# A change to a kernel

A Trainium2 kernel in raw Bass. Each change is traced through the code before it is run; then its result is given, and at the end why.

## The inputs

The reference program's inputs, by name, type and shape:

~~~text
x: float32 [3125, 256]
src: int32 [50000]
dst: int32 [50000]
edge_attr_16: float32 [50000, 16]
edge_type_3: int32 [50000]
node_type_6: int32 [3125]
L0_gnn_Wk: float32 [6, 256, 256]
L0_gnn_bk: float32 [6, 256]
L0_gnn_Wq: float32 [6, 256, 256]
L0_gnn_bq: float32 [6, 256]
L0_gnn_Wv: float32 [6, 256, 256]
L0_gnn_bv: float32 [6, 256]
L0_gnn_relation_pri: float32 [3, 8]
L0_gnn_Wa: float32 [3, 32, 32]
L0_gnn_Wm: float32 [3, 32, 32]
L0_gnn_ln_g: float32 [256]
L0_gnn_ln_b: float32 [256]
L0_mix_Wqkv: float32 [768, 256]
L0_mix_ln1_g: float32 [256]
L0_mix_ln1_b: float32 [256]
L0_mix_W1: float32 [256, 256]
L0_mix_b1: float32 [256]
L0_mix_W2: float32 [256, 256]
L0_mix_b2: float32 [256]
L0_mix_ln2_g: float32 [256]
L0_mix_ln2_b: float32 [256]
L0_ffn_attention_mask: float32 [8, 1, 1, 128]
L0_ffn_wr: float32 [256, 1]
L0_ffn_br: float32 [1]
L0_ffn_w1: float32 [256, 1024]
L0_ffn_b1: float32 [1024]
L0_ffn_w2: float32 [1024, 256]
L0_ffn_b2: float32 [256]
~~~

## The kernel

This version passes the check below. Parts that the changes do not touch are left out, as marked.

~~~python
from contextlib import ExitStack
import numpy as np
import concourse.bass as bass
import concourse.mybir as mybir
F32 = mybir.dt.float32
I32 = mybir.dt.int32
BF16 = mybir.dt.bfloat16
ALU = mybir.AluOpType
ACT = mybir.ActivationFunctionType
AX = mybir.AxisListType.X
ds = bass.ds
P = 128
N, D = 3125, 256
C = D // P
H, DK = 8, 32
NTY, ETY = 6, 3
TH = ETY * H
NT = -(-N // P)
NP = NT * P
LAST = N - (NT - 1) * P
NS = (N + NTY * (P - 1)) // P
E = 50000
EG = 4
BT = 2 * EG
NB = -(-E // (P * BT))
# ... lines 26 to 33 stand in the diff
KW = WN * ETY
NPASS = -(-N // (2 * WN))
ERAW = -(-ET // P)
UN, CG = 6, 3
MIX_PARTS = [(t, min(2, NT - t)) for t in range(0, NT, 2)]
HP = P // 2
SEARCH_AT = 6
SEARCH_STEPS = 4 + NT + 4
SELECT_STEPS = 1 + C + 1 + 4
NU = -(-NG // UN)
NCK = -(-NG // CG)
RW = 2 * WN
CR = CG * RW
HALF_AT = 5
H_OF = (2 * (HALF_AT + 1) * UN, NHG - 2 * (HALF_AT + 1) * UN)
H_AT = (0, H_OF[0])
HW = max(H_OF)
EARLY = 5
EARLY_AT = HALF_AT + 3
STATS_AT = (13, 14, 15)
T_AT = 1
W_AT = T_AT + NHG
W_HALF = W_AT + H_OF[0] * WN
AR = W_AT + NHG * WN
GR, XR = 8, 6
F = 4 * D
FJ = F // P
KSEL = max(1, int(0.5 * N)) - 1
EPS_LN, EPS_ATTN = 1e-5, 1e-6
BIG = -3.0e38
EMPTY = -1.0e30
BITS, ROUNDS = 4, 8
GT, NQ, COUNT_AT = 2, 2, 28
TURNS = 7, 8
FS = FJ // NQ
NPER = -(-NT // GT)
def build(nc, a, out):
    def scratch(name, shape, dt=F32):
        return nc.dram_tensor(name, shape, dt, kind="Internal").ap()
    kv_d = scratch("kv_scratch", (NP + NS * P, 2 * D))
    q_d = scratch("q_scratch", (NP + NS * P, ETY * D))
    xn_d = scratch("xn_scratch", (NP, D))
    mix_d = scratch("mix_scratch", (NP, D))
    agg_d = scratch("agg_scratch", (AR, D))
    v_d = scratch("edge_v_scratch", (NB, P, BT * D))
    key_d = scratch("key_scratch", (ET, P), BF16)
    x_d = a["x"]
    q_rows = q_d.rearrange("n (t d) -> (n t) d", d=D)
    with ExitStack() as ctx:
        def sb(name, shape, dt=F32):
            return ctx.enter_context(nc.sbuf_tensor(name, shape, dt))
        class Arena:
            def __init__(self, name, size):
                self.t, self.size, self.at = sb(name, [P, size]), size, 0
            def reset(self, at=0):
                self.at = at
            def take(self, *shape):
                n = int(np.prod(shape))
                v = self.t[:, self.at:self.at + n]
                self.at += n
                assert self.at <= self.size, self.at
                if len(shape) == 2:
                    return v.rearrange("p (a b) -> p a b", b=shape[1])
                if len(shape) == 3:
                    return v.rearrange("p (a b c) -> p a b c", b=shape[1], c=shape[2])
                if len(shape) == 4:
                    return v.rearrange("p (a b c d) -> p a b c d", b=shape[1], c=shape[2], d=shape[3])
                return v
# ... lines 102 to 104 left out
        wmix = sb("wmix", [P, 4 * C * D])
        wqT, w1T, w2T = (wmix[:, i * C * D:(i + 1) * C * D].rearrange("p (c o) -> p c o", c=C) for i in range(3))
# ... lines 107 to 137 left out
        big = Arena("big", NG * C * 2 * KW + RING_BIG * EG * 2 * D)
        edge = Arena("edge", 7808)
# ... lines 140 to 172 left out
        tiles_f = big.take(NTY)
        start_f = big.take(NTY + 1)
        pos_f = big.take(NT)
        tile_i, lane_i = big.take(NT).bitcast(I32), big.take(NT).bitcast(I32)
        tile_f, lane_f = big.take(NT), big.take(NT)
        pad_f, slot_f, empty_f = (big.take(NS) for _ in range(3))
        stats = big.take(NT, 6)
        mv_all = big.take(NT, 2)
        var_all = big.take(NT)
        rstd_all = big.take(NT)
        slot_ty = big.take(NS)
        slot_tyi = big.take(NS).bitcast(I32)
        from_i = big.take(NS).bitcast(I32)
        to_i = big.take(NS).bitcast(I32)
        xs_at = big.at
        xs = big.take(2, D)
        xT_s = big.take(2, D)
        kmin = big.take(2, D)
        kexp = big.take(2, D)
        kf = big.take(2, D)
        state = edge.take(C, D + 1)
        stateT = edge.take(C, C * P)
        nmr_all = edge.take(NT)
        xg = edge.take(2, D)
        xgT = edge.take(2, D)
        wq = edge.take(2, C * D)
        qT = edge.take(2, C * P)
        mix_end = big.at
        big.reset(mix_at)
        qmin = big.take(2, D)
        qexp = big.take(2, D)
        qf = big.take(2, D)
        tx = big.take(2, D)
        xh = big.take(2, D)
        x1T = big.take(3, D)
        hT = big.take(2, D)
        assert big.at <= rel_end
        big.reset(xs_at)
        x2m = big.take(2, D)
        mo = big.take(2, D)
        den = big.take(2, H)
        sts, mvs, rss = big.take(4, 6), big.take(4, 2), big.take(4, 2)
        nmr = big.take(2)
        x1g = big.take(3, D)
        assert big.at <= mix_end
        tab_at = edge.at
        lane_of = edge.take(NT, P // 2).rearrange("p a b -> p (a b)").bitcast(BF16).rearrange("p (t m) -> p t m", m=P)
        slot_of_node = edge.take(NT, NS).rearrange("p a b -> p (a b)").bitcast(BF16).rearrange("p (t m) -> p t m", m=2 * NS)
        in_tile = edge.take(NT, NS)
        edge.reset(tab_at)
        tab_kv = edge.take(2, 2 * D)
        tab_q = edge.take(2, ETY * D)
        xr = edge.take(2, D)
        edge.reset()
        big.reset()
# ... lines 228 to 234 stand in the diff
        oneh = edge.take(RING, 2, P)
        qwin = edge.take(QRING, D)
        s3 = edge.take(2, (BT + 1) * TH)
        ex = edge.take(2, BT * TH)
        mx = edge.take(2, P)
        ysum = edge.take(D)
        neg_key = edge.take(ET)
        iota_m, iota_mi = edge.take(64), edge.take(64).bitcast(I32)
        gap = edge.take(4, 64)
        edge.reset()
        big.reset()
        fb_s = big.take(ET, H)
        fb_s3 = big.take(ET, TH)
        fb_qi = big.take(ET).bitcast(I32)
        fb_idx = big.take(BT).bitcast(I32)
        fb_idq = big.take(BT).bitcast(I32)
        big.reset(kv_at + 2 * EG * 2 * D)
        fb_q = big.take(BT, D)
        fb_f = big.take(ET)
        fb_in = big.take(ET)
        big.reset(kv_at + 4 * EG * 2 * D)
        fb_w = big.take(ET, H)
        fb_acc = big.take(C, KW + 1)
        fb_iota = big.take(KW + 1)
        fb_off = big.take(1)
        fb_m = big.take(TH)
        fb_mT = big.take(1)
        big.reset(kv_at)
        fb_v = big.take(BT, D)
        fb_oh = big.take(BT, KW + 1)
        rows_c = edge.take(NT, D)
        selT = edge.take(C, ETY, P)
        sel96 = edge.take(TH)
        mneg = edge.take(1)
        fexp = edge.take(NB)
        fz = edge.take(NB)
        ftot = edge.take(2)
        fac = edge.take(NB)
        base_p = edge.take(2, 2)
        slot_p, in_p, tail_f = (edge.take(2) for _ in range(3))
        node_f, last_f, cnt_f, is_head, no_row = (edge.take(NT) for _ in range(5))
        last_i, cnt_i = (edge.take(NT).bitcast(I32) for _ in range(2))
        junk = edge.take(NHG)
        edge.reset()
        big.reset(kv_at)
        fw1 = big.take(C, F)
        fw2 = big.take(FJ, D)
# ... lines 282 to 288 stand in the diff
        base_f = vecs["L0_mix_b2"][:, 0:NHG + 1]
        heads, tails, total = wqT, w1T, w2T
        big.reset()
        cols_c = big.take(C, NP)
        ga, xn = big.take(GR, D), big.take(GR, D)
        gb = big.take(3, D)
        x3 = big.take(XR, D)
        xo2 = big.take(D)
        sm3, mv3, rs3 = big.take(3, 6), big.take(3, 2), big.take(3, 2)
        sm4, mv4, rs4 = big.take(3, 6), big.take(3, 2), big.take(3, 2)
        fh = big.take(2, FJ, GT * P)
        tri3 = big.take(P)
        limit, room = big.take(1), big.take(1)
        digits_i, cand_i, bits_i = (big.take(15).bitcast(I32) for _ in range(3))
        flip_i, top_i, digit_i, theta_i = (big.take(1).bitcast(I32) for _ in range(4))
        reach = big.take(15, NT)
        counts, enough = big.take(15), big.take(15)
        marks = big.take(2, NT)
        ahead = big.take(NT)
        run = [big.take(NT) for _ in range(2)]
        assert big.at <= kv_at
        psum = ctx.enter_context(nc.psum_tensor("ps", [P, 8 * 512], F32))
        ps = [psum[:, i * 512:(i + 1) * 512] for i in range(8)]
        hslot = [psum[:, i * 1024:(i + 1) * 1024] for i in range(2)]
        stage_sems, stage_no, settled = [], [0], [None]
        def sem(name):
            stage_sems.append(nc.alloc_semaphore(name=f"s{stage_no[0]}_{name}"))
            return stage_sems[-1]
        def pair(name):
            return [sem(f"{name}0"), sem(f"{name}1")]
        def new_stage():
            if stage_sems:
                nc.clear_and_free_semaphores(stage_sems)
                nc.all_engine_barrier()
            stage_sems.clear()
            stage_no[0] += 1
            settled[0] = sem("settled")
        def settle(eng):
            eng.sem_inc(settled[0], 1)
        class Tile:
            def __init__(self, i, k, n):
                self.i, self.k, self.n, self.t = i, k, n, 2 * i + k
            def at(self, d):
                j = self.k + d
                v = Tile(self.i + j // 2, j % 2, self.n)
                return None if isinstance(v.t, int) and not 0 <= v.t < self.n else v
        def flat(n, body, more=0):
            for t in range(n + more):
                body(Tile(t // 2, t % 2, n))
        def seen(eng, event, tile, unit=1):
            if tile is not None and isinstance(event, list):
                eng.wait_ge(event[tile.k], unit * (tile.i + 1))
            elif tile is not None:
                eng.wait_ge(event, tile.t + 1)
        def seen_all(eng, event, n, unit=1):
            seen(eng, event, Tile((n - 1) // 2, (n - 1) % 2, n), unit)
# ... lines 345 to 360 left out
        def at_least(eng, event, count):
            if count > 0:
                eng.wait_ge(event, count)
# ... lines 364 to 412 left out
        with nc.Block() as block:
            @block.sync
            def _(sp):
# ... lines 416 to 454 left out
                for g in range(P // DK):
                    sp.dma_start(bd_a[g * DK:(g + 1) * DK, 0, :, g % 2 * DK:(g % 2 + 1) * DK],
                                 a["gnn_WaT"].rearrange("t k d -> k t d")).then_inc(s_bd, 16)
                    sp.dma_start(bd_m[g * DK:(g + 1) * DK, :, g * DK:(g + 1) * DK],
# ... lines 459 to 499 left out
            def _(pool):
# ... lines 501 to 525 left out
                for v, pat in ((hmask[:, 0:P].rearrange("p (g m) -> p g m", m=DK), [[-DK, 4], [0, DK]]),
                               (hmask[:, P:P + 4], [[-DK, 4]])):
                    c(pool.affine_select(out=v, in_=v, compare_op=ALU.is_ge, fill=0.0, base=0, pattern=pat,
                                         channel_multiplier=1))
                    c(pool.affine_select(out=v, in_=v, compare_op=ALU.is_ge, fill=0.0, base=DK - 1,
# ... lines 531 to 608 left out
            def _(act):
# ... lines 610 to 627 left out
                for t in range(NT):
                    front(t + 1)
                    act.wait_ge(k_ps, t + 1)
                    at_least(act, exp_done, t - 1)
                    act.activation(kmin[:, t % 2, :], ps[2 + t % 2][:, 0:D], ACT.Relu, scale=-1.0).then_inc(min_done, 1)
                    at_least(act, kf_done, t - 1)
# ... lines 634 to 721 left out
            def _(pe):
# ... lines 723 to 729 left out
                def front(t):
# ... lines 731 to 733 left out
                    at_least(pe, cols_done, t - 1)
# ... lines 735 to 746 left out
                def turn_edges(j, turn):
                    pe.wait_ge(s_rawf, 1)
                    at_least(pe, s_edge, turn)
# ... lines 750 to 755 left out
                for t in range(NT):
# ... lines 757 to 759 left out
                    at_least(pe, kf_done, t - 1)
# ... lines 761 to 918 left out
            def _(dve):
# ... lines 920 to 1027 left out
                def scaled_blocks():
                    dve.wait_ge(s_bias, 16 * N_BIAS)
                    dve.wait_ge(s_bd, 16 * (P // DK) * 2)
# ... lines 1031 to 1033 left out
                    c(dve.tensor_scalar(pri[:, :], pri[:, :], float(1.0 / np.sqrt(DK).astype(np.float32)), None, ALU.mult))
                    for ch in (1, 0):
                        for hf in range(2):
                            r = slice(hf * HP, (hf + 1) * HP)
                            h = 4 * ch + 2 * hf
                            c(dve.tensor_tensor(bd_a[r, ch, :, :].rearrange("p t (h d) -> p t h d", d=DK),
                                                bd_a[r, 0, :, :].rearrange("p t (h d) -> p t h d", d=DK),
                                                pri[r, :].rearrange("p (t h d) -> p t h d", t=ETY, d=1)
                                                [:, :, h:h + 2, :].to_broadcast([HP, ETY, 2, DK]), ALU.mult))
# ... lines 1043 to 1046 left out
                for t in range(NT):
                    at_least(dve, acc_done, t - 1)
# ... lines 1049 to 1145 left out
                def attend(t):
# ... lines 1147 to 1154 left out
                    cm(dve.tensor_tensor(tx[:, t.k, :].rearrange("p (c h d) -> p c h d", c=C, d=DK),
                                         t3d[:, :, 0:P].rearrange("p c (h d) -> p c h d", d=DK),
                                         den[:, t.k, :].rearrange("p (c h d) -> p c h d", c=C, d=1).to_broadcast([P, C, 4, DK]),
# ... lines 1158 to 1194 left out
            got = [sem(f"rows_in{k}") for k in range(RING)]
            qin = [sem(f"q_window_in{k}") for k in range(QRING)]
            kin = [sem(f"key_rows_in{k}") for k in range(KRING)]
            ab, oh, oc, qd, pr, sc, ms, yd, ye, ud, ue = (sem(n) for n in (
# ... lines 1199 to 1213 left out
            mB_ps = ps[1][:, P:P + TH]
            z_ps = ps[1][0:4 * TH, 160:160 + NB]
            sum_ps = ps[2][:, 0:2 * P]
            own_ps = {NG - 3: ps[4][:, 0:2 * P], NG - 2: ps[5][:, 0:2 * P], NG - 1: ps[6][:, 0:2 * P]}
            own_rows = {NG - 3: dist, NG - 2: ohT[:, 1, :], NG - 1: ohT[:, 0, :]}
            def sums_of(g):
                return own_ps[g] if g in own_ps else sum_ps
            def rows_of_sums(g):
                return own_rows[g] if g in own_rows else ysum
            scr = ps[3][:, 0:2 * BT * H].rearrange("p (u k) -> p u k", u=2)
            wgt = ps[3][:, 2 * BT * H:4 * BT * H].rearrange("p (u k) -> p u k", u=2)
            qr_ps = [psum[:, (4 + 2 * u) * 512:(6 + 2 * u) * 512] for u in range(2)]
            fac_ps = [ps[7][:, 0:ETY * NB], ps[0][:, 0:ETY * NB]]
            def in_range(g):
                return 0 <= g < NG
            def passes_of(eng):
                return eng.value_load(npass_i[0:1, 0:1], min_val=1, max_val=NPASS)
            @block.sync
            def _(sp):
                def q_window(g):
                    s, u = g % QRING, g // QRING
                    at_least(sp, qd, g - QRING + 1)
                    for hg in range(2):
                        at = sp.value_load(base_q[0:1, 2 * g + hg:2 * g + hg + 1], min_val=0, max_val=ETY * (NP - KW // ETY - 1))
                        sp.dma_start(qwin[64 * hg:64 * hg + 64, s, :], q_rows[ds(at, 64), :]).then_inc(qin[s], 16)
                def keys(b):
                    if not in_range(2 * b):
                        return
                    s = b % KRING
                    at_least(sp, ab, 2 * (b - KRING) + 2)
                    rows_b = key_d[BT * b:BT * (b + 1), :].rearrange("(u h k) c -> h u (k c)", u=2, h=2)
                    for hg in range(2):
                        sp.dma_start(keyr[64 * hg:64 * hg + 64, s, :, :], rows_b[hg:hg + 1, :, :].to_broadcast([64, 2, 2 * P])
                                     ).then_inc(kin[s], 16)
                sp.wait_ge(s_end, 2)
                keys(0)
                q_window(0)
                q_window(1)
                keys(1)
                for b in range(1, NB):
                    keys(b + 1)
                    q_window(2 * b)
                    q_window(2 * b + 1)
                n = passes_of(sp)
                with sp.If(n > 1):
                    sp.wait_ge(fb_d, 16 * (NB + 1))
                    sp.wait_ge(fb_p, 1)
                    with sp.Fori(0, NPASS) as r:
                        for hg in range(2):
                            with sp.Fori(0, NB) as b:
                                sp.wait_ge(fb_k, (2 * r + hg) * NB + b + 1)
                                settle(sp)
                                sp.dma_start(fb_v.rearrange("p k d -> p (k d)"),
                                             v_d[ds(b, 1), :, :].rearrange("b p d -> p (b d)")).then_inc(fb_h, 16)
            @block.gpsimd
# ... lines 1269 to 1275 stand in the diff
                                                bass.IndirectOffsetOnAxis(ap=src_i[:, e:e + 1], axis=0)).then_inc(got[s], 16)
                pool.iota(tail_i[:, :], pattern=[[H_AT[1] * WN, 2]], base=W_AT, channel_multiplier=WN)
                pool.iota(node_i3[:, :], pattern=[[P, NT]], base=0, channel_multiplier=1)
                pool.wait_ge(s_end, 1)
                rows_of(0)
                rows_of(1)
                pool.wait_ge(s_end, 2)
                pool.iota(iota_mi, pattern=[[1, 64]], base=0, channel_multiplier=0).then_inc(s_ni, 1)
                for g in range(2, NG):
                    rows_of(g)
                c = Chain(pool, pd)
                pool.wait_ge(yd, NG - RING)
                pool.sem_clear(range(table_sems[0].num, table_sems[-1].num + 1))
                pool.sem_inc(s_fresh, 1)
                c(pool.memset(selT, 0.0))
                for ch in range(C):
                    v = selT[:, ch, :, :].rearrange("p t (g d) -> p t g d", d=DK)
                    c(pool.affine_select(out=v, in_=v, compare_op=ALU.not_equal, fill=1.0, base=-4 * ch,
                                         pattern=[[-H, ETY], [-1, 4], [0, DK]], channel_multiplier=1))
                c(pool.memset(sel96, 0.0))
                for q in range(4):
                    c(pool.affine_select(out=sel96, in_=sel96, compare_op=ALU.not_equal, fill=1.0, base=-TH * q,
                                         pattern=[[-1, TH]], channel_multiplier=1))
                assert c.n == SELECT_STEPS
                n = passes_of(pool)
                with pool.If(n > 1):
                    pool.wait_ge(fb_a, 1)
                    pool.iota(base_i[:, :], pattern=[[WN, NHG]], base=0, channel_multiplier=0)
                    pool.iota(fb_acc.bitcast(I32).rearrange("p a b -> p (a b)")[:, 0:KW + 1], pattern=[[1, KW + 1]], base=0,
                              channel_multiplier=0).then_inc(fb_v3, 1)
                    with pool.Fori(0, NB) as b:
                        pool.wait_ge(fb_c, b + 1)
                        pool.wait_ge(fb_d, 16 * (b + 1))
                        settle(pool)
                        pool.tensor_copy(fb_idx, src_i[:, ds(b * BT, BT)]).then_inc(fb_l, 1)
                        pool.tensor_copy(fb_idq, fb_qi[:, ds(b * BT, BT)]).then_inc(fb_l, 1)
                        pool.wait_ge(fb_l, 2 * b + 2)
                        settle(pool)
                        for k in range(BT):
                            pool.indirect_dma_start(kv[:, k // EG, k % EG, :], None, kv_d[0:N, :],
                                                    bass.IndirectOffsetOnAxis(ap=fb_idx[:, k:k + 1], axis=0)
                                                    ).then_inc(fb_b, 16)
                            pool.indirect_dma_start(fb_q[:, k, :], None, q_rows[0:N * ETY, :],
                                                    bass.IndirectOffsetOnAxis(ap=fb_idq[:, k:k + 1], axis=0)
                                                    ).then_inc(fb_b, 16)
                    pool.iota(tail_i[:, :], pattern=[[H_AT[1] * WN, 2]], base=W_AT, channel_multiplier=WN)
                    pool.iota(node_i3[:, :], pattern=[[P, NT]], base=0, channel_multiplier=1).then_inc(fb_v3, 1)
            @block.scalar
            def _(act):
                def distances(g):
                    if not in_range(g):
                        return
                    b = g // 2
                    act.wait_ge(kin[b % KRING], 32 * (b // KRING + 1))
                    at_least(act, oh, g)
                    act.activation(dist, keyr[:, b % KRING, g % 2, :], ACT.Abs, bias=iota_n[:, :]).then_inc(ab, 1)
                    at_least(act, qd, g - 1)
                    act.wait_ge(ab, g + 1)
                    act.activation(ohT[:, g % 2, :], dist, ACT.Relu, bias=ones[:, 0:1], scale=-1.0).then_inc(oh, 1)
                def onehots(g):
# ... lines 1336 to 1340 left out
                    at_least(act, oc, g)
                    for hg in range(2):
                        for k in range(2):
                            e = EG * g + 2 * hg + k
                            ins = act.activation(gap[:, 2 * k + hg, :], iota_m, ACT.Abs, bias=neg_key[:, e:e + 1])
                    ins.then_inc(gp, 1)
                    at_least(act, yd, g - RING + 1)
                    act.wait_ge(gp, g + 1)
                    act.activation(oneh[:, g % RING, :, :].rearrange("p k m -> p (k m)"), gap.rearrange("p a m -> p (a m)"),
                                   ACT.Relu, bias=ones[:, 0:1], scale=-1.0).then_inc(oc, 1)
                def exponentials(b):
                    if not in_range(2 * b):
                        return
                    act.wait_ge(sbt, b + 1)
                    at_least(act, zz, b - 1)
                    at_least(act, ws, b - 1)
                    act.activation(ex[:, b % 2, :], s3[:, b % 2, 0:BT * TH], ACT.Exp).then_inc(exd, 1)
                def keep_rows(g):
                    if not in_range(g):
                        return
                    act.wait_ge(yd, g + 1)
                    if g in own_rows:
                        act.wait_ge(oh, NG)
                        act.wait_ge(qd, NG)
                    act.activation(rows_of_sums(g), sums_of(g), ACT.Copy).then_inc(ye, 1)
                def keep_sums(g):
                    if not in_range(g):
                        return
                    act.wait_ge(ud, g + 1)
                    act.activation(ustore[:, g, :, :].rearrange("p c (g k) -> p c g k", g=2),
                                   sums_of(g).rearrange("p (c g k) -> p c g k", c=C, g=2)[:, :, :, 0:KW], ACT.Copy
                                   ).then_inc(ue, 1)
                act.wait_ge(s_end, 2)
                distances(0)
                for b in range(-1, NB - 1):
                    keep_sums(2 * b - 4)
                    if b >= 0:
                        distances(2 * b + 2)
                    keep_rows(2 * b - 3)
                    exponentials(b - 1)
                    onehots(2 * b)
                    keep_sums(2 * b - 3)
                    distances(2 * b + 3)
                    keep_rows(2 * b - 2)
                    onehots(2 * b + 1)
                keep_sums(NG - 6)
                keep_rows(NG - 5)
                exponentials(NB - 2)
                onehots(NG - 2)
                keep_sums(NG - 5)
                onehots(NG - 1)
                exponentials(NB - 1)
                def factors_exp(k):
                    act.wait_ge(mr, NB + k)
                    act.activation(fexp[0:TH, :], mall[0:TH, :], ACT.Exp, bias=mneg[0:TH, :]).then_inc(exd, 1)
                def spread_factors(k, ch):
                    act.wait_ge(mB, NB + C * (k - 1) + ch + 1)
                    act.activation(fsp[:, ch, :, :].rearrange("p t (b u) -> p (t b) u", u=2),
                                   fac_ps[ch].rearrange("p (a u) -> p a u", u=1).to_broadcast([P, ETY * NB, 2]),
                                   ACT.Copy).then_inc(s_zk, 1)
                factors_exp(1)
                keep_rows(NG - 4)
                keep_rows(NG - 3)
                act.wait_ge(zz, NB)
                act.activation(zsb[0:4 * TH, :], z_ps, ACT.Copy).then_inc(s_zk, 1)
                keep_rows(NG - 2)
# ... lines 1407 to 1413 stand in the diff
                keep_sums(NG - 1)
                n = passes_of(act)
                with act.If(n > 1):
                    act.wait_ge(s_zk, 1)
                    act.sem_inc(fb_d, 16)
                    with act.Fori(0, NB) as b:
                        act.wait_ge(fb_b, 16 * 2 * BT * (b + 1))
                        settle(act)
                        act.dma_start(v_d[ds(b, 1), :, :].rearrange("b p (k d) -> p (b k) d", d=D),
                                      kv[:, 0:2, :, :].rearrange("p s k d -> p (s k) d")[:, :, D:2 * D]).then_inc(fb_d, 16)
                    act.wait_ge(fb_f1, 2)
                    act.activation(fb_s3, fb_s3, ACT.Exp).then_inc(fb_n, 1)
                    factors_exp(2)
                    for ch in range(C):
                        spread_factors(2, ch)
            @block.tensor
            def _(pe):
                def target_rows(g):
                    if not in_range(g):
                        return
                    s = g % QRING
                    pe.wait_ge(oh, g + 1)
                    pe.wait_ge(qin[s], 32 * (g // QRING + 1))
                    at_least(pe, pr, g - 1)
                    for k in range(2):
                        for hg in range(2):
                            ins = pe.matmul(qr_ps[g % 2][:, (2 * hg + k) * D:(2 * hg + k + 1) * D],
                                            ohT[64 * hg:64 * hg + 64, g % 2, k * P:(k + 1) * P],
                                            qwin[64 * hg:64 * hg + 64, s, :], start=True, stop=True)
                    ins.then_inc(qd, 1)
                def window_sums(g):
                    if not in_range(g):
                        return
                    pe.wait_ge(ms, g + 1)
                    pe.wait_ge(oc, g + 1)
                    if g in own_ps:
                        pe.wait_ge(pr, NG)
                    else:
                        at_least(pe, ue, g)
                    s = g % RING
# ... lines 1454 to 1460 stand in the diff
                        return
                    pe.wait_ge(ye, g + 1)
                    for ch in range(C):
                        ins = pe.transpose(sums_of(g)[:, ch * P:(ch + 1) * P], rows_of_sums(g)[:, ch * P:(ch + 1) * P],
                                           ident[:, :])
                    ins.then_inc(ud, 1)
                def totals(b):
                    if not in_range(2 * b):
                        return
                    pe.wait_ge(exd, b + 1)
                    for u in range(2):
                        ins = pe.matmul(z_ps[:, b:b + 1], ex[:, b % 2, u * 4 * TH:(u + 1) * 4 * TH], ones[:, 0:1],
                                        start=(u == 0), stop=(u == 1))
                    ins.then_inc(zz, 1)
                def turn_maxima(b):
                    if not in_range(2 * b):
                        return
                    pe.wait_ge(mxd, b + 1)
                    at_least(pe, mr, b)
                    pe.transpose(ps[1][:, 0:P], mx[:, b % 2, :], ident[:, :]).then_inc(mT, 1)
                def spread_maxima(b):
                    if not in_range(2 * b):
                        return
                    pe.wait_ge(mr, b + 1)
                    at_least(pe, sbt, b)
                    pe.matmul(mB_ps, mall[0:TH, b:b + 1].to_broadcast([TH, P]), ident[0:TH, 0:TH],
                              start=True, stop=True).then_inc(mB, 1)
                def turn_bases(k):
                    pe.wait_ge(s_ed, 1 + k)
                    for part in range(2):
                        for o in range(2):
                            ins = pe.matmul(ps[0][0:HW, 2 * o + part:2 * o + part + 1],
                                            base_f[0:1, H_AT[part] + o:H_AT[part] + o + HW], ones[0:1, 0:1], start=True, stop=True)
                    ins.then_inc(s_baseT, 1)
                pe.wait_ge(s_end, 2)
                pe.wait_ge(s_ed, 1)
                for b in range(-1, NB - 1):
                    if b == SEARCH_AT - 2:
                        turn_bases(1)
                    target_rows(2 * b + 1)
                    turn_sums(2 * b - 4)
                    turn_maxima(b - 1)
                    window_sums(2 * b - 3)
                    spread_maxima(b - 1)
                    turn_sums(2 * b - 3)
                    totals(b - 1)
                    target_rows(2 * b + 2)
                    window_sums(2 * b - 2)
                target_rows(NG - 1)
                turn_sums(NG - 6)
                turn_maxima(NB - 2)
                window_sums(NG - 5)
                spread_maxima(NB - 2)
                turn_sums(NG - 5)
                totals(NB - 2)
                turn_maxima(NB - 1)
# ... lines 1517 to 1540 left out
                with pe.If(n > 1):
# ... lines 1542 to 1549 left out
                    with pe.Fori(0, NPASS) as r:
                        for hg in range(2):
                            with pe.Fori(0, NB) as b:
                                pe.wait_ge(fb_i, (2 * r + hg) * NB + b + 1)
# ... lines 1554 to 1563 left out
            def _(dve):
                c = Chain(dve, vd)
                def products(g):
                    if not in_range(g):
                        return
                    u = g % RING
                    dve.wait_ge(got[u], 64 * (g // RING + 1))
                    dve.wait_ge(qd, g + 1)
                    k_rows = kv_slots[u][:, :, 0:D]
                    dve.tensor_tensor(k_rows, k_rows, qr_ps[g % 2].rearrange("p (k d) -> p k d", d=D), ALU.mult
                                      ).then_inc(pr, 1)
                def head_sums(g):
                    if not in_range(g):
                        return
                    dve.wait_ge(pr, g + 1)
                    dve.tensor_reduce(scr[:, g // 2 % 2, (g % 2) * EG * H:(g % 2 + 1) * EG * H].rearrange("p (k h) -> p k h", h=H),
                                      kv_slots[g % RING][:, :, 0:D].rearrange("p k (h d) -> p k h d", d=DK), AX, ALU.add
                                      ).then_inc(sc, 1)
                def tiles_by_type(b):
                    return s3[:, b % 2, 0:BT * TH].rearrange("p (k j) -> p k j", j=TH)
                def mark(b):
                    if not in_range(2 * b):
                        return
                    dve.wait_ge(sc, 2 * b + 2)
                    at_least(dve, exd, b - 1)
                    dve.tensor_tensor(s3[:, b % 2, 0:BT * TH].rearrange("p (k t h) -> p k t h", t=ETY, h=H),
                                      scr[:, b % 2, :].rearrange("p (k t h) -> p k t h", t=1, h=H).to_broadcast([P, BT, ETY, H]),
                                      mask3[:, BT * b:BT * (b + 1), :].rearrange("p k (t h) -> p k t h", h=1)
                                      .to_broadcast([P, BT, ETY, H]), ALU.add).then_inc(mk, 1)
                def maxima(b):
                    if not in_range(2 * b):
                        return
                    dve.wait_ge(mk, b + 1)
                    at_least(dve, mT, b - 1)
                    dve.tensor_reduce(mx[:, b % 2, 0:TH], s3[:, b % 2, :].rearrange("p (k j) -> p j k", j=TH), AX, ALU.max
                                      ).then_inc(mxd, 1)
                def maximum(b):
                    if not in_range(2 * b):
                        return
                    dve.wait_ge(mT, b + 1)
                    dve.tensor_reduce(mall[0:TH, b:b + 1], mT_ps, AX, ALU.max).then_inc(mr, 1)
                def subtract(b):
                    if not in_range(2 * b):
                        return
                    dve.wait_ge(mB, b + 1)
                    v = tiles_by_type(b)
                    dve.tensor_tensor(v, v, mB_ps.rearrange("p (k j) -> p k j", k=1).to_broadcast([P, BT, TH]), ALU.subtract
                                      ).then_inc(sbt, 1)
                def weights(b):
                    if not in_range(2 * b):
                        return
                    dve.wait_ge(exd, b + 1)
                    dve.tensor_reduce(wgt[:, b % 2, :].rearrange("p (k h) -> p k h", h=H),
                                      ex[:, b % 2, :].rearrange("p (k t h) -> p k h t", t=ETY, h=H), AX, ALU.add
                                      ).then_inc(ws, 1)
                def messages(g):
# ... lines 1620 to 1627 stand in the diff
                dve.memset(mall[:, :], 0.0)
                dve.memset(s3[:, 0, BT * TH:(BT + 1) * TH], EMPTY)
                dve.memset(s3[:, 1, BT * TH:(BT + 1) * TH], EMPTY)
                c(dve.memset(mx, 0.0))
                dve.sem_inc(s_ed, 1)
                dve.tensor_scalar(neg_key, keyb[:, :], -1.0, None, ALU.mult).then_inc(s_nk, 1)
                dve.wait_ge(s_ni, 1)
                dve.tensor_copy(iota_m, iota_mi).then_inc(s_im, 1)
                def float_bases(chain):
                    chain(dve.memset(base_f[:, NHG:NHG + 1], 8191.0))
                    chain(dve.tensor_copy(base_f[:, 0:NHG], base_i[:, :]))
                    dve.sem_inc(s_ed, 1)
                def first_index(chain):
                    chain(dve.tensor_copy(tail_f, tail_i[:, :]))
                    chain(dve.tensor_copy(node_f, node_i3[:, :]))
                def shared_nodes(chain, part, k):
                    if part == 0:
                        dve.wait_ge(s_baseT, k)
                        chain(dve.tensor_copy(base_p[0:HW, :, :], ps[0][0:HW, 0:4].rearrange("p (o a) -> p o a", o=2)))
                    dve.tensor_scalar(same_h[part], base_f[0:HW, 0:NHG], base_p[0:HW, 0, part:part + 1], None, ALU.is_equal)
                    dve.tensor_scalar(same_t[part], base_f[0:HW, 0:NHG], base_p[0:HW, 1, part:part + 1], None, ALU.is_equal)
                def tail_rows(chain):
                    chain(dve.tensor_tensor(slot_p[0:HW, :], base_p[0:HW, 1, :], base_p[0:HW, 0, :], ALU.subtract))
                    chain(dve.tensor_scalar(in_p[0:HW, :], slot_p[0:HW, :], 1.0, None, ALU.is_ge))
                    chain(dve.scalar_tensor_tensor(in_p[0:HW, :], slot_p[0:HW, :], float(WN), in_p[0:HW, :], ALU.is_lt,
                                                   ALU.mult))
                    chain(dve.tensor_tensor(slot_p[0:HW, :], slot_p[0:HW, :], tail_f[0:HW, :], ALU.add))
                    chain(dve.tensor_tensor(tail_i[0:HW, :], slot_p[0:HW, :], in_p[0:HW, :], ALU.mult))
                def base_steps(chain):
                    chain(dve.tensor_copy(step_f[:, 0:1], base_f[:, 0:1]))
                    chain(dve.tensor_tensor(step_f[:, 1:NHG], base_f[:, 1:NHG], base_f[:, 0:NHG - 1], ALU.subtract))
                    chain(dve.tensor_scalar(step_f[:, :], step_f[:, :], 4096.0, None, ALU.add))
                def last_base(chain, t):
                    chain(dve.scalar_tensor_tensor(junk, base_f[:, 0:NHG], node_f[:, t:t + 1], step_f[:, :], ALU.is_le, ALU.mult,
                                                   accum_out=last_f[:, t:t + 1]))
                def node_rows(chain, part):
                    if part == 0:
                        chain(dve.tensor_copy(last_i, last_f))
                        chain(dve.tensor_scalar(cnt_i, last_i, 12, None, ALU.arith_shift_right))
                        chain(dve.tensor_scalar(last_i, last_i, 4095, None, ALU.bitwise_and))
                        chain(dve.tensor_copy(cnt_f, cnt_i))
                        chain(dve.tensor_copy(last_f, last_i))
                    elif part == 1:
                        chain(dve.tensor_tensor(last_f, node_f, last_f, ALU.subtract))
                        chain(dve.tensor_scalar(is_head, last_f, 0.0, None, ALU.is_equal))
                        chain(dve.tensor_scalar(no_row, cnt_f, 0.0, None, ALU.is_equal))
                        chain(dve.scalar_tensor_tensor(no_row, last_f, float(WN), no_row, ALU.is_ge, ALU.max))
                    elif part == 2:
                        chain(dve.scalar_tensor_tensor(last_f, cnt_f, float(WN), last_f, ALU.mult, ALU.add))
                        chain(dve.scalar_tensor_tensor(cnt_f, cnt_f, float(T_AT + WN - W_AT - 1), last_f, ALU.add, ALU.subtract))
                        chain(dve.tensor_tensor(cnt_f, cnt_f, is_head, ALU.mult))
                        chain(dve.tensor_tensor(last_f, last_f, cnt_f, ALU.add))
                    else:
                        chain(dve.tensor_scalar(cnt_f, last_f, -1.0, float(WN - W_AT), ALU.mult, ALU.add))
                        chain(dve.tensor_tensor(cnt_f, cnt_f, no_row, ALU.mult))
                        chain(dve.tensor_tensor(last_f, last_f, cnt_f, ALU.add))
# ... lines 1684 to 1743 left out
                with dve.If(n > 1):
# ... lines 1745 to 1752 left out
                    with dve.Fori(0, NB) as b:
                        dve.wait_ge(fb_b, 16 * 2 * BT * (b + 1))
                        c2.turn(b, 1)
                        k_rows = kv[:, 0:2, :, :].rearrange("p s k d -> p (s k) d")[:, :, 0:D]
                        c2(dve.tensor_tensor(k_rows, k_rows, fb_q, ALU.mult))
                        settle(dve)
                        dve.tensor_reduce(fb_s[:, ds(b * BT, BT), :], k_rows.rearrange("p k (h d) -> p k h d", d=DK), AX,
# ... lines 1760 to 1762 left out
                    c1(dve.tensor_tensor(fb_s3.rearrange("p e (t h) -> p e t h", h=H),
                                         fb_s.rearrange("p e (t h) -> p e t h", t=1).to_broadcast([P, ET, ETY, H]),
                                         mask3[:, :, :].rearrange("p e (t h) -> p e t h", h=1).to_broadcast([P, ET, ETY, H]),
# ... lines 1766 to 1788 left out
                    with dve.Fori(0, NPASS) as r:
                        for hg in range(2):
                            cw.turn(2 * r + hg, 9)
# ... lines 1792 to 1796 left out
                            with dve.Fori(0, NB) as b:
                                i = (2 * r + hg) * NB + b
# ... lines 1799 to 1803 left out
                                v = fb_v.rearrange("p k (h d) -> p k h d", d=DK)
                                dve.tensor_tensor(v, v, fb_w[:, ds(b * BT, BT), :].rearrange("p k (h d) -> p k h d", d=1)
                                                  .to_broadcast([P, BT, H, DK]), ALU.mult).then_inc(fb_i, 1)
# ... lines 1807 to 1811 left out
                            dve.wait_ge(fb_k, (2 * r + hg + 1) * NB + 1)
                            settle(dve)
                            cw(dve.tensor_copy(
                                ustore[:, ds(r, 1), :, hg * KW:(hg + 1) * KW].rearrange("p a c k -> p (a c) k"),
# ... lines 1816 to 1878 left out
            def _(sp):
# ... lines 1880 to 1901 left out
                def load_xn(t):
                    at_least(sp, ad, t - GR + 1)
# ... lines 1904 to 1948 left out
            def _(pool):
# ... lines 1950 to 1970 left out
                def gather(t):
                    if t >= NT:
                        return
                    at_least(pool, g1, t - GR + 1)
# ... lines 1975 to 2012 left out
            def _(act):
                act.wait_ge(s_fresh, 1)
                for ck in range(NCK):
                    k, n = ck // (UN // CG), chunk_groups(ck) * RW
                    act.wait_ge(ck_ps, ck + 1)
                    at_least(act, ck_st[k % 2], 16 * (k // 2))
# ... lines 2019 to 2035 left out
                def gelu(p, q):
                    w = nodes_in(p)
                    at_least(act, y_in, period(p - 1)[0] if p else 0)
# ... lines 2039 to 2058 left out
            def _(pe):
# ... lines 2060 to 2068 left out
                for ck in range(NCK):
# ... lines 2070 to 2072 left out
                    at_least(pe, ck_kept, ck - 3)
# ... lines 2074 to 2088 left out
                def turn(t):
# ... lines 2090 to 2092 left out
                    at_least(pe, x3_Tc, t - 1)
# ... lines 2094 to 2100 left out
                def up(p, q):
# ... lines 2102 to 2104 left out
                    at_least(pe, hd, p * NQ + q - 1)
# ... lines 2106 to 2111 left out
                def down(t):
                    p, at = period_of(t), place(t) * P
                    pe.wait_ge(hd, (p + 1) * NQ)
                    at_least(pe, y_ok, t - 1)
# ... lines 2116 to 2153 left out
            def _(dve):
# ... lines 2155 to 2170 left out
                def gnn_var(i):
                    dve.wait_ge(st3, i + 1)
                    at_least(dve, r3, 2 * (i - 2))
                    dve.bn_aggr(mv3[:, i % 3, :], sm3[:, i % 3, :]).then_inc(v3, 1)
                def gained(i):
                    dve.wait_ge(v3, i + 1)
                    at_least(dve, rwd, i - 2)
# ... lines 2178 to 2187 left out
                def ffn_var(i):
                    dve.wait_ge(st4, i + 1)
                    at_least(dve, r4, 2 * (i - 2))
                    dve.bn_aggr(mv4[:, i % 3, :], sm4[:, i % 3, :]).then_inc(v4, 1)
                def normed(i):
                    dve.wait_ge(r4, 2 * i + 2)
                    dve.wait_ge(v4, i + 1)
                    at_least(dve, x3_T, i - XR + 1)
                    at_least(dve, gt, i - XR + 1)
# ... lines 2197 to 2201 left out
                def gate(i):
                    at_least(dve, gt, i)
# ... lines 2204 to 2242 left out
                for k in range(NU):
                    if k == 0 or (k + 1) * UN > NG - 4:
                        dve.wait_ge(ue, min(NG, max(NG - 4, (k + 1) * UN)))
                    at_least(dve, ck_ps, chunks_through(k - 2) if k > 1 else 0)
# ... lines 2247 to 2359 left out
~~~

## The check

Each version is built for the chip and then run in the instruction-level simulator with its race detector on. The run must end, and the outputs must be finite and agree with the reference within bounds. A version can fail by a data race, a semaphore race, a deadlock, NaN or inf, wrong values, a read of memory that it has not written, or a refusal by the build. The simulator fills memory that was never written with NaN and refuses most reads of bytes that still belong to an earlier tile. The race detector takes semaphore waits and drains, with what follows from them, as order. Queue order serves between TensorE's matmuls and transposes, except in the row-tile case below; on another engine it does not order a compute instruction's write after an earlier compute instruction's read, whatever the distance. It also counts as data races, when nothing orders them, two engines on one PSUM bank and 32-partition quadrant, reads included; two matmuls from different row tiles of one tiling mode into one bank and quadrant; and two Pool instructions in which different Q7 cores both read or both write the same 16 partitions, the cores being counted from each operand's start partition. A wait on an engine's compute instruction covers its earlier compute instructions. Most reads of SBUF or PSUM bytes last written under another tensor's name are refused, padding included.

## Change 1, to the kernel above

~~~diff
--- before.py
+++ after.py
@@ -26,8 +26,9 @@
 ET = NB * BT
 NG = ET // EG
 NHG = 2 * NG
-RING = 7
-RING_BIG = RING - 1
+RING = 6
+RING_BIG = RING
+MRING = 3
 QRING = 4
 KRING = 2
 WN = 21
@@ -228,7 +229,8 @@
         ustore = big.take(NG, C, 2 * KW)
         kv_at = big.at
         kv = big.take(RING_BIG, EG, 2 * D)
-        kv_slots = [kv[:, s, :, :] for s in range(RING_BIG)] + [wmix[:, :].rearrange("p (k d) -> p k d", k=EG)]
+        kv_slots = [kv[:, s, :, :] for s in range(RING_BIG)]
+        msg = [wmix[:, i * EG * D:(i + 1) * EG * D].rearrange("p (k d) -> p k d", k=EG) for i in range(2)] + [edge.take(EG, D)]
         keyr = edge.take(KRING, P * 2).rearrange("p a b -> p (a b)").bitcast(BF16).rearrange("p (b u j) -> p b u j", u=2, j=2 * P)
         ohT = edge.take(2, 2 * P)
         dist = edge.take(2 * P)
@@ -282,7 +284,6 @@
         stg = [big.take(C, ETY, UN * RW) for _ in range(2)]
         keep = big.take(2, UN // CG, D)
         fsp = big.take(C, ETY, NG)
-        FSP_FREE = max(g for g in range(NG) if g % RING == (big.at - 1 - kv_at) // (EG * 2 * D)) + 1
         zrow = big.take(D)
         same_h = [vecs[name][0:HW, 0:NHG] for name in ("L0_mix_ln1_g", "L0_mix_ln1_b")]
         same_t = [vecs[name][0:HW, 0:NHG] for name in ("L0_mix_ln2_g", "L0_mix_ln2_b")]
@@ -1269,7 +1270,7 @@
             def _(pool):
                 def rows_of(g):
                     s = g % RING
-                    at_least(pool, yd, g - RING + 1)
+                    at_least(pool, ms, g - RING + 1)
                     for k in range(EG):
                         e = EG * g + k
                         pool.indirect_dma_start(kv_slots[s][:, k, :], None, kv_d[0:N, :],
@@ -1407,7 +1408,7 @@
                 keep_sums(NG - 4)
                 keep_rows(NG - 1)
                 keep_sums(NG - 3)
-                act.wait_ge(yd, FSP_FREE)
+                act.wait_ge(ms, NG)
                 spread_factors(1, 0)
                 spread_factors(1, 1)
                 keep_sums(NG - 2)
@@ -1454,7 +1455,7 @@
                     for k in range(2):
                         for hg in range(2):
                             ins = pe.matmul(sums_of(g)[64 * hg:64 * hg + 64, :], oneh[:, s, k, hg * 64:hg * 64 + 64],
-                                            kv_slots[s][:, 2 * hg + k, D:2 * D], start=(k == 0), stop=(k == 1))
+                                            msg[g % MRING][:, 2 * hg + k, :], start=(k == 0), stop=(k == 1))
                     ins.then_inc(yd, 1)
                 def turn_sums(g):
                     if not in_range(g):
@@ -1620,8 +1621,9 @@
                     if not in_range(g):
                         return
                     dve.wait_ge(ws, g // 2 + 1)
+                    at_least(dve, yd, g - MRING + 1)
                     v = kv_slots[g % RING][:, :, D:2 * D].rearrange("p k (h d) -> p k h d", d=DK)
-                    dve.tensor_tensor(v, v, wgt[:, g // 2 % 2, (g % 2) * EG * H:(g % 2 + 1) * EG * H]
+                    dve.tensor_tensor(msg[g % MRING].rearrange("p k (h d) -> p k h d", d=DK), v, wgt[:, g // 2 % 2, (g % 2) * EG * H:(g % 2 + 1) * EG * H]
                                       .rearrange("p (k h d) -> p k h d", h=H, d=1).to_broadcast([P, EG, H, DK]), ALU.mult
                                       ).then_inc(ms, 1)
                 dve.wait_ge(s_end, 2)
~~~

### Trace

1. The hunks, in order.
   - Constants: `RING` 7 to 6, `RING_BIG` stays 6, `MRING = 3` is new. This touches `oneh`, the `got` semaphores and every `g % RING`.
   - Buffers: `kv_slots` loses its slot in `wmix`. `msg` is two halves of `wmix` plus `edge.take(EG, D)`, placed before `keyr`, so later `edge` tiles shift.
   - `FSP_FREE` is removed.
   - `rows_of` waits on `ms` instead of `yd`.
   - The scalar engine waits `ms >= NG` before `spread_factors(1, 0)`.
   - `window_sums` reads `msg[g % MRING]` as its moving operand.
   - `messages` waits on `yd` and writes `msg`.

2. Sizes. E = 50000 and BT = 8, so NB = ceil(50000/1024) = 49, ET = 392, NG = 98 and NHG = 196. `wmix` holds 4·2·256 = 2048 floats. Two pieces of EG·D = 1024 fill it exactly. The `msg` view `[P, 4, 256]` agrees with the `(h d)` rearrangement and with the matmul's 256 columns. The operands are SBUF F32, as before.

3. Is a kv slot refilled too early? `rows_of(g)` waits `ms >= g - 5`, which means message g-6 is complete.
   - For g = 6 that is ms 1, and for g = 97 it is ms 92, the message of group 91, which used the same slot 1.
   - `messages` now reads the V half and writes elsewhere. The K half is finished earlier, because the message waits `ws`, which follows `exd`, `sbt`, `mk` and `sc`.
   - The matmul no longer reads kv. This closes on `at_least(pool, ms, g - RING + 1)`.

4. Is a `msg` slot overwritten while TensorE reads it? `messages(g)` waits `yd >= g - 2`, so the sum of group g-3 is complete. For g = 3 that is yd 1, and for g = 97 it is yd 95, group 94, slot 1. The reader waits `pe.wait_ge(ms, g + 1)`. Both directions are closed.

5. Can the new wait close a cycle? `window_sums(94)` needs `ms` 95, `oc` 95 and `ue` 94. `keep_sums(93)` supplies the last of these, and it precedes `onehots(97)` on the scalar queue. The wait for `ms` 98 stands after `keep_sums(95)`. `messages(97)` needs yd 95 only. `messages` itself needs nothing from `keep_sums(96)`. The order of the vector engine's calls is left out. The printed lines show no cycle.

6. `fsp` lies above `kv_at`, over kv slots. Its writes come after `ms >= 98`, when every message has read its V rows. That is stricter than one slot's release, so it closes.

7. The `edge` layout is added up in floats per partition from `edge.reset()`.
   - `msg[2]` 0–1024, `keyr` 1024–1536, `ohT` 1536–2048, `dist` 2048–2304.
   - `oneh` (6·256) 2304–3840, `qwin` 3840–4864, `s3` (2·9·24 = 432) 4864–5296, `ex` 5296–5680.
   - `mx` 5680–5936, `ysum` 5936–6192, `neg_key` (392) 6192–6584.
   - `iota_m` 6584–6648, `iota_mi` 6648–6712, `gap` 6712–6968.
   - The limit is 7808, so the arena's assert holds and the build has room.
   - Before the change the sum was 6968 - 1024 + 256 = 6200.

8. Which other views share these bytes? After the next `edge.reset()` come `rows_c = edge.take(NT, D)`, 25·256 = 6400 floats at 0–6400, and `selT = edge.take(C, ETY, P)`, 768 floats at 6400–7168. The fallback tiles between them come from `big`. Formerly the edge stage ended at 6200, below `selT`. Now `selT` covers `neg_key` from index 208 on, all of `iota_m` and `iota_mi`, and all of `gap`.

9. Who writes `selT`, and when? GpSimd runs `for g in range(2, NG): rows_of(g)`, then `pool.wait_ge(yd, NG - RING)`, that is yd 92, then `c(pool.memset(selT, 0.0))` and the selects. Its last `rows_of(97)` waited ms 92. yd 92 means the sum of group 91 is complete, which implies `oc` 92, so `onehots(0)` to `onehots(91)` are done.

10. Are the scalar engine's later uses of those bytes ordered before the memset? `onehots(g)` reads `iota_m` and `neg_key[:, e:e + 1]` with e = 4g + 2hg + k, writes `gap`, then reads `gap` after `at_least(act, yd, g - RING + 1)`.
   - For g = 97 that is yd 92, the very value GpSimd waits for. The final read of `gap` and the write of `selT` are released by one event, with nothing between them.
   - For g = 92 to 96 no wait of GpSimd covers `oc` 93 to 97 either.
   - The indices 4·92 = 368 to 391 of `neg_key` lie inside `selT`.
   - Lines 1336 to 1340, left out, open `onehots` on the scalar queue. A wait ordering it after the memset would have to stand there, but no printed line suggests one, and such an order would leave `iota_m` zeroed.

11. Could another engine's path order it? The memset's only released event is yd 92, and `Chain` orders only GpSimd's own steps as printed. The Trainium skill's architecture page says engines run in parallel and synchronise only through semaphores, so issue time gives no order. The pair `onehots(97)` against `memset(selT)` is an unordered write against reads, and the `gap` write against `selT` is an unordered write against a write.

12. The values would suffer as well: `iota_m` zeroed gives wrong one-hots for the last groups, and `gap` landing on `selT` corrupts the factor selection. The `rows_c` range now covers `msg[2]`, with its writers left out. Both come behind the race.

13. Weighing. The kv and `msg` rings are correctly guarded and the space fits. The shift of the `edge` tail past 6400 puts live `gap`, `iota_m` and `neg_key` under `selT`, which GpSimd clears after yd 92 while the scalar engine still has one-hots to make. The missing order is there on every schedule, so the race detector is expected to report it before any output comparison; wrong values rank second.

Verdict before the run: it fails with a data race (chance of passing: 4 in 100).

### Result

The version failed with a data race.

~~~text
RaceCondition: Single-core race (core 0)
READ(edge) without proper synchronization with prior op WRITE(edge) which is Pool instruction #678, but this READ is only synchronized with Pool instructions through #293.
Prior Instruction I-11320 :  PL Memset out=[dt.float32@edge_set+6400:[[7808, 128], [1, 768]]] mode=Const constant=0  update:S[s1_edge_pool_step]++1
Current Instruction I-13327 : ACT Activation wait:S[s1_onehot]>=94 out=[dt.float32@edge_set+6712:[[7808, 128], [1, 64]]] in=[dt.float32@edge_set+6584:[[7808, 128], [1, 64]], dt.float32@edge_set+6568:[[7808, 128], [1, 1]], 1, 0] func=ActivationFunctionType.Abs 
~~~

## Trying a fix

Step 10 found this. `edge_set+6400` with 768 is `memset(selT, 0.0)`; the Activation of `onehots(94)` reads `iota_m` at 6584 and `neg_key` at 6568 = 6192 + 4·94. A repair must return the tail below 6400; two `msg` slots in `wmix` do.

~~~diff
--- before.py
+++ after.py
@@ -29,5 +29,5 @@
 RING = 6
 RING_BIG = RING
-MRING = 3
+MRING = 2
 QRING = 4
 KRING = 2
@@ -231,5 +231,5 @@
         kv = big.take(RING_BIG, EG, 2 * D)
         kv_slots = [kv[:, s, :, :] for s in range(RING_BIG)]
-        msg = [wmix[:, i * EG * D:(i + 1) * EG * D].rearrange("p (k d) -> p k d", k=EG) for i in range(2)] + [edge.take(EG, D)]
+        msg = [wmix[:, i * EG * D:(i + 1) * EG * D].rearrange("p (k d) -> p k d", k=EG) for i in range(2)]
         keyr = edge.take(KRING, P * 2).rearrange("p a b -> p (a b)").bitcast(BF16).rearrange("p (b u j) -> p b u j", u=2, j=2 * P)
         ohT = edge.take(2, 2 * P)
~~~

Without the third slot `gap` ends at 5944, below `selT` at 6400. `messages(g)` now waits yd g - 1. In the loop `keep_rows(2 * b - 3)` before `exponentials(b - 1)` already implies that count. Only the last two messages wait for more, yd 95 and 96; a cycle there would need an unfavourable order in the left-out vector and TensorE tails. `window_sums(95)` uses its own bank, so this is unlikely. Chance of passing: 82 in 100.

The patched version passed the check.

The run confirms that with two `msg` slots in `wmix` the race is gone and no cycle closes in the left-out tails, at whose order the forecast guessed; the patched version was not run on a chip. The patch cures the fault and gives up the third slot. "A repair must return the tail below 6400" is false: the tail could stay where it is if GpSimd waited for `oc` 98 before the memset, which orders every one-hot before it. That version was not run.

## Why change 1 failed

Bytes that a later layout reuses need order between the old tile's last access and the new tile's first write. Before the change the tail's end at 6200 kept these tiles clear of `selT`. The rule on order through waits is the check's. A chip could be harmed: the Trainium skill's architecture page calls unsynced access by parallel engines a real hazard, and the memset can destroy operands still needed. That harm was not run.

The trace in hindsight. The trace's verdict was right, with the real cause. Steps 7 to 10 decided it; the layout sum holds.

Step 10 is false in "For g = 92 to 96 no wait of GpSimd covers `oc` 93 to 97 either". `yd` 92 implies `ue` 91, set by `keep_sums(90)`, which follows `onehots(92)` and `onehots(93)` on the scalar queue. The unordered groups are 94 to 97, and the `neg_key` indices at risk are 376 to 391. Its "released by one event" is false too: `keep_rows(93)`, which stands before `onehots(97)` on the scalar queue, already waits `yd` 94, so that read is released later than the memset and still has no order with it.

Step 5 is false: "`messages(97)` needs yd 95 only"; it also waits `ws` 49.

Step 5 rested on a left-out call order and step 10 on left-out lines of `onehots`; the first result settles the latter. Step 12's wrong values were not run. Its `rows_c` overlap with `msg[2]` is gone in the patched version, which has no `msg[2]`.

To carry over. When a change takes more of an arena that later layouts reuse, add up the shifted tail against the next layout's tiles and follow the first writer's wait, through other engines' waits, to each engine's last access, read or write, to the old tiles.
